# A change to a kernel

A Trainium2 kernel in raw Bass. Each change is traced through the code before it is run; then its result is given, and at the end why.

## The inputs

From the reference program:

~~~python
kernel_name = 'mk_seq_preln_d2_jaxref_r8_7bec94'
~~~

The reference program's inputs, by name, type and shape:

~~~text
L0_attn_hidden_states: float32 [2, 512, 256]
L0_attn_k_cache: float32 [2, 512, 16, 16]
L0_attn_v_cache: float32 [2, 512, 16, 16]
L0_attn_cos: float32 [2, 512, 16]
L0_attn_sin: float32 [2, 512, 16]
L0_attn_Wq: float32 [256, 256]
L0_attn_Wk: float32 [256, 256]
L0_attn_Wv: float32 [256, 256]
L0_attn_Wo: float32 [256, 256]
L0_attn_Wg: float32 [256, 256]
L0_attn_Wb: float32 [256, 16]
L0_attn_conv_wq: float32 [256, 4]
L0_attn_conv_wk: float32 [256, 4]
L0_attn_conv_wv: float32 [256, 4]
L0_attn_norm_w: float32 [16]
L0_ffn_gate_w: float32 [8, 256]
L0_ffn_expert_fc1: float32 [8, 176, 256]
L0_ffn_expert_fc2: float32 [8, 176, 256]
L0_ffn_expert_proj: float32 [8, 256, 176]
L0_ffn_shared_fc1: float32 [704, 256]
L0_ffn_shared_fc2: float32 [704, 256]
L0_ffn_shared_proj: float32 [256, 704]
L0_ffn_shared_gate_w: float32 [1, 256]
L1_attn_Wqkv: float32 [256, 2560]
L1_attn_Wo: float32 [2048, 256]
L1_ffn_gate_w: float32 [16, 256]
L1_ffn_w_gate: float32 [16, 176, 256]
L1_ffn_w_up: float32 [16, 176, 256]
L1_ffn_w_down: float32 [16, 256, 176]
~~~

## The kernel

This version passes the check below. Parts that the changes do not touch are left out, as marked.

~~~python
from contextlib import ExitStack
import numpy as np
import concourse.bass as bass
from concourse import mybir
P = 128
BATCH, SEQ, DIM = 2, 512, 256
TOK = BATCH * SEQ
NT = TOK // P
KD = DIM // P
HALF = TOK // 2
EPS = 1e-5
H0, D0, CONV = 16, 16, 4
CH = 16
NCH = SEQ // CH
HH = P // D0
HQ, HKV, DH = 16, 2, 128
REP = HQ // HKV
THETA = 10000.0
SCALE = 0.08838834764831845
SOFTCAP = 30.0
KT = SEQ // P
P_OFF = [0, 512, 1024, 896]
P_ALL = 1280
MOE = [(8, 2, 176, 704), (16, 6, 176, 0)]
MOE_TILES = [-(-(e * f + s) // P) for e, k, f, s in MOE]
MOE_GATES = [e + (1 if s else 0) for e, k, f, s in MOE]
PIECES = 3
ARENA = 39300
STAGES = ("attn0", "ffn0", "attn1", "ffn1")
F32 = mybir.dt.float32
BF16 = mybir.dt.bfloat16
ALU = mybir.AluOpType
ACT = mybir.ActivationFunctionType
AX = mybir.AxisListType
class Signal:
    def __init__(self, sem):
        self.sem, self.n = sem, 0
    def by(self, instruction, k=1):
        self.n += k
        return instruction.then_inc(self.sem, k)
def build(nc, io):
    ctx = ExitStack()
    with ctx:
        def sb(name, shape, dt=F32):
            return ctx.enter_context(nc.sbuf_tensor(name, shape, dt))
        def sem(name):
            return ctx.enter_context(nc.semaphore(name))
        bank = [ctx.enter_context(nc.psum_tensor(f"bank{i}", [P, 512], F32)) for i in range(8)]
# ... lines 49 to 80 left out
        class Norm:
            def dve(self, dve, arrived):
# ... lines 83 to 91 left out
                for half in range(2):
                    tiles = slice(half * 4, half * 4 + 4)
                    dve.wait_ge(ln_std, half + 1)
                    ln_rs.by(nc.vector.reciprocal(rstd[:, tiles], std[:, tiles]))
# ... lines 96 to 99 left out
            def act(self, act):
                for half in range(2):
                    tiles = slice(half * 4, half * 4 + 4)
                    act.wait_ge(ln_mv.sem, 4 * half + 4)
                    nc.scalar.activation(std[:, tiles], mv[:, tiles, 1], ACT.Sqrt, bias=eps_ln[:]).then_inc(ln_std, 1)
                for q in range(2 * KD):
                    half, k = q // KD, q % KD
                    act.wait_ge(ln_tp, q + 1)
                    nc.scalar.copy(xnT[:, k, half * HALF:(half + 1) * HALF], bank[q][:]).then_inc(ln_xT, 1)
            def pe(self, pe):
                for q in range(2 * KD):
                    half, k = q // KD, q % KD
                    pe.wait_ge(ln_xn, 4 * (half + 1))
                    for j in range(4):
                        mm = nc.tensor.transpose(bank[q][:, j * P:(j + 1) * P],
                                                 xn[:, half * 4 + j, k * P:(k + 1) * P], ident[:])
                    mm.then_inc(ln_tp, 1)
# ... lines 117 to 143 left out
        def _(pool):
            pool.memset(eps_ln[:], EPS).then_inc(s_eps, 1)
            pool.memset(warm[:], 0.0).then_inc(s_eps, 1)
            attn0.pool(pool)
            rest.pool(pool)
        @block.scalar
        def _(act):
            act.wait_ge(s_eps, 2)
            nc.scalar.activation(warm[:, 1:2], warm[:, 0:1], ACT.Sqrt)
            norm.act(act)
            attn0.act(act)
            rest.act(act, attn0)
        @block.tensor
        def _(pe):
            pe.wait_ge(s_id.sem, 16)
            norm.pe(pe)
            attn0.pe(pe)
            rest.pe(pe, attn0)
        @block.vector
        def _(dve):
            norm.dve(dve, s_x)
            attn0.dve(dve)
            rest.dve(dve, attn0)
def make_rest(nc, io, sem, sb, arena, bank, g):
# ... lines 168 to 172 left out
    def at(off, n):
        assert off + n <= ARENA
        return arena[:, off:off + n]
# ... lines 176 to 180 left out
    NGRP, NH = BATCH * HKV, BATCH * HQ
# ... lines 182 to 184 left out
    qr, rt, ru, on, oT = (at(16912 + SEQ * i, SEQ) for i in range(5))
# ... lines 186 to 189 left out
    NW = 4
# ... lines 191 to 194 left out
    class Scratch:
        def __init__(self, s, base):
            E, NE = MOE[s][0], MOE_GATES[s]
            sizes = [4 * E, 4 * E, 12, 4 * NE, 4 * E * E, 4 * E * E]
            offs = [base + sum(sizes[:i]) for i in range(len(sizes))]
            lg, ex, sm, cw, gt, eq = (at(o, n) for o, n in zip(offs, sizes))
            v3 = lambda a, n: a.rearrange("p (t e) -> p t e", e=n)
            self.lg, self.ex, self.cw, self.sm = v3(lg, E), v3(ex, E), v3(cw, NE), sm.rearrange("p (a t) -> p a t", a=3)
            self.gt, self.eq = (a.rearrange("p (t i j) -> p t i j", t=4, i=E) for a in (gt, eq))
            self.gtf, self.eqf = gt, eq
    scr = [Scratch(0, 38276), Scratch(1, 24000)]
    IT, LAST = [], []
    for s in range(2):
        T = MOE_TILES[s]
# ... lines 209 to 217 left out
    F1, F1H1, F1S, F1END = 37, 59, 78, 84
    assert len(IT) == F1END and IT[F0H1][1] == 1 and IT[F1][0] == 1 and IT[F1H1][1] == 1 and IT[F1S][4] == 256
    slot_of = lambda M: IT[M][5] % NW
    loads_of = lambda M: 16 * (IT[M][5] // NW + 1)
    pieces = []
    for s, half, i, c0, n, L in IT:
        E, _, F, _ = MOE[s]
# ... lines 225 to 229 left out
    Y = [[(bank[2], bank[3]), (bank[6], bank[7])], [(bank[0], bank[1]), (bank[6], bank[7])]]
    LN = [(t, 4 + t) for t in range(4)] + [(0, 1), (4, 5), (2, 3), (6, 7)] + [(0, 1), (2, 3), (4, 5), (6, 7)]
    LN_RES = [1, 2, 3, 4, 6, 6, 7, 8, 10, 10, 12, 12]
    LN_OLD = [0, 0, 0, 0, 2, 2, 4, 4, 5, 7, 6, 8]
    LN_BANK = [bank[7], bank[7], bank[6], bank[7], bank[2], bank[3], bank[2], bank[2], bank[2], bank[2], bank[6], bank[7]]
    RT = [(0, 2, bank[6]), (0, 4, bank[6]), (1, 10, bank[2]), (1, 12, bank[6])]
    RT_EXP = [2, 4, 5, 6]
    b_q, b_s, b_o, b_y = bank[2], (bank[3], bank[4], bank[5]), (bank[0], bank[1]), (bank[6], bank[7])
    K_AT, V_AT = {4: 2, 10: 3}, {6: 2, 12: 3}
# ... lines 239 to 259 left out
    cw_dram = nc.dram_tensor("cw_rows", (4, 16, HALF), F32, kind="Internal").ap()
    class Rest:
        def ln_stats(self, dve, e):
            sl = 2 * (e % 4)
            dve.wait_ge(s_xres.sem, LN_RES[e])
            for i, n in enumerate(LN[e]):
                ln_st.by(nc.vector.bn_stats(stats[:, sl + i, :], x_sb[:, n, :]))
            dve.wait_ge(ln_st.sem, ln_st.n)
            for i in range(2):
                ln_mv.by(nc.vector.bn_aggr(mv[:, sl + i, :], stats[:, sl + i, :]))
        def ln_std(self, act, e):
            sl = 2 * (e % 4)
            act.wait_ge(ln_mv.sem, NT + 2 * e + 2)
            nc.scalar.activation(std[:, sl:sl + 2], mv[:, sl:sl + 2, 1], ACT.Sqrt, bias=eps_ln[:]).then_inc(ln_std, 1)
        def ln_norm(self, dve, e):
            sl = 2 * (e % 4)
            dve.wait_ge(ln_std, 2 + e + 1)
            ln_rs.by(nc.vector.reciprocal(rstd[:, sl:sl + 2], std[:, sl:sl + 2]))
            dve.wait_ge(ln_rs.sem, ln_rs.n)
            if LN_OLD[e]:
                dve.wait_ge(ln_tp, 4 + LN_OLD[e])
            for i, n in enumerate(LN[e]):
                nc.vector.tensor_scalar(xn[:, n, :], x_sb[:, n, :], mv[:, sl + i, 0:1], rstd[:, sl + i:sl + i + 1],
                                        ALU.subtract, ALU.mult).then_inc(ln_xn, 1)
        def ln_turn(self, pe, e):
            pe.wait_ge(ln_xn, NT + 2 * e + 2)
            for k in range(KD):
                for i, n in enumerate(LN[e]):
                    mm = nc.tensor.transpose(LN_BANK[e][:, (2 * k + i) * P:(2 * k + i + 1) * P],
                                             xn[:, n, k * P:(k + 1) * P], ident[:])
            mm.then_inc(ln_tp, 1)
        def ln_evac(self, act, e):
            act.wait_ge(ln_tp, 4 + e + 1)
            if e < 4:
                v6 = xnT[:].rearrange("p k (g b u x) -> p k g b u x", g=2, b=BATCH, u=2)
                dst = v6[:, :, e // 2, :, e % 2, :]
                src = LN_BANK[e][:].rearrange("p (k b x) -> p k b x", k=KD, b=BATCH)
            else:
                dst = (xnT2 if e < 8 else xnT[:])[:, :, LN[e][0] * P:(LN[e][0] + 2) * P]
                src = LN_BANK[e][:].rearrange("p (k t) -> p k t", k=KD)
            nc.scalar.copy(dst, src).then_inc(ln_xT, 1)
        def logits(self, pe, r):
            s, need, bk = RT[r]
            NE = MOE_GATES[s]
            pe.wait_ge(ln_xT, 4 + need)
            for l in range(4):
                for k in range(KD):
                    c = r % 2 * HALF + l * P
                    mm = nc.tensor.matmul(bk[:, l * NE:(l + 1) * NE], xnT[:, k, c:c + P], rw[s][:, k, :],
                                          start=(k == 0), stop=(k == KD - 1), skip_group_check=True)
            mm.then_inc(s_lg, 1)
        def step(self, dve, ins):
            s_r.by(ins)
            dve.wait_ge(s_r.sem, s_r.n)
        def route_a(self, dve, r):
            s, _, bk = RT[r]
            E, NE, c = MOE[s][0], MOE_GATES[s], scr[s]
            ps = bk[:, 0:4 * NE].rearrange("p (t e) -> p t e", e=NE)[:, :, 0:E]
            dve.wait_ge(s_lg, r + 1)
            self.step(dve, nc.vector.tensor_reduce(c.sm[:, 0, :], ps, AX.X, ALU.max))
            nc.vector.tensor_tensor(c.lg[:], ps, c.sm[:, 0, :].unsqueeze(2).to_broadcast([P, 4, E]),
                                    ALU.subtract).then_inc(s_sub, 1)
        def exps(self, act, r):
            s, _, bk = RT[r]
            E, NE, c = MOE[s][0], MOE_GATES[s], scr[s]
            act.wait_ge(s_sub, r + 1)
            s_exp.by(nc.scalar.activation(c.ex[:], c.lg[:], ACT.Exp))
            if NE > E:
                s_exp.by(nc.scalar.activation(c.sm[:, 2, :], bk[:, 0:4 * NE].rearrange("p (t e) -> p t e", e=NE)[:, :, E],
                                              ACT.Exp, scale=-1.0))
        def route_b1(self, dve, r):
            s = RT[r][0]
            E, c, step = MOE[s][0], scr[s], self.step
            dve.wait_ge(s_exp.sem, RT_EXP[r])
            step(dve, nc.vector.tensor_reduce(c.sm[:, 0, :], c.ex[:], AX.X, ALU.add))
            step(dve, nc.vector.reciprocal(c.sm[:, 1, :], c.sm[:, 0, :]))
            step(dve, nc.vector.tensor_tensor(c.ex[:], c.ex[:], c.sm[:, 1, :].unsqueeze(2).to_broadcast([P, 4, E]), ALU.mult))
            p_i = c.ex.unsqueeze(3).to_broadcast([P, 4, E, E])
            p_j = c.ex.unsqueeze(2).to_broadcast([P, 4, E, E])
            step(dve, nc.vector.tensor_tensor(c.gt[:], p_j, p_i, ALU.is_gt))
            step(dve, nc.vector.tensor_tensor(c.eq[:], p_j, p_i, ALU.is_equal))
        def route_b2(self, dve, r):
            s = RT[r][0]
            E, c, step = MOE[s][0], scr[s], self.step
            eqf = c.eqf.rearrange("p (t n) -> p t n", t=4)
            step(dve, nc.vector.tensor_tensor(eqf, eqf, tri[s][:].unsqueeze(1).to_broadcast([P, 4, E * E]), ALU.mult))
            step(dve, nc.vector.tensor_tensor(c.gtf, c.gtf, c.eqf, ALU.add))
        def route_b3(self, dve, r):
            s = RT[r][0]
            E, NE, K, c, step = MOE[s][0], MOE_GATES[s], MOE[s][1], scr[s], self.step
            step(dve, nc.vector.tensor_reduce(c.lg[:], c.gt[:], AX.X, ALU.add))
            if r % 2:
                dve.wait_ge(s_ct, r)
            if NE > E:
                step(dve, nc.vector.tensor_scalar(c.sm[:, 2, :], c.sm[:, 2, :], 1.0, None, ALU.add))
                step(dve, nc.vector.reciprocal(c.cw[:, :, E], c.sm[:, 2, :]))
            nc.vector.scalar_tensor_tensor(out=c.cw[:, :, 0:E], in0=c.lg[:], scalar=float(K), in1=c.ex[:],
                                           op0=ALU.is_lt, op1=ALU.mult).then_inc(s_cw, 1)
        def cw_turn(self, pe, r):
            s, _, bk = RT[r]
            pe.wait_ge(s_cw, r + 1)
            for l in range(4):
                mm = nc.tensor.transpose(bk[0:MOE_GATES[s], l * P:(l + 1) * P], scr[s].cw[:, l, :], ident[:])
            mm.then_inc(s_ct, 1)
        def cw_evac(self, act, r):
            s, _, bk = RT[r]
            act.wait_ge(s_ct, r + 1)
            if r >= 2:
                act.wait_ge(s_h, F0H1 if r == 2 else F0END)
            nc.scalar.copy(cwT[0:MOE_GATES[s], r % 2, :], bk[0:MOE_GATES[s], :]).then_inc(s_cwT, 1)
        def load_gu(self, sp, L):
            s = 0 if L < 2 * MOE_TILES[0] else 1
            i = (L if s == 0 else L - 2 * MOE_TILES[0]) % MOE_TILES[s]
            if L >= NW:
                sp.wait_ge(s_pu, LAST[L - NW] + 1)
            sp.dma_start(w_gu[:, L % NW, :], io[f"w_gu{s}"][i]).then_inc(s_gu[L % NW], 16)
        def load_dn(self, sp, L):
            s = 0 if L < 2 * MOE_TILES[0] else 1
            i = (L if s == 0 else L - 2 * MOE_TILES[0]) % MOE_TILES[s]
            if L >= NW:
                sp.wait_ge(s_pd, LAST[L - NW] + 1)
            sp.dma_start(w_dn[:, L % NW, :], io[f"w_dn{s}"][i]).then_inc(s_dn[L % NW], 16)
        def load_cb(self, sp, M):
            s, half, i, c0, n, L = IT[M]
            if i == 0:
                sp.wait_ge(s_cwd, 16 * (2 * s + half + 1))
            if M >= 3:
                sp.wait_ge(s_h, M - 2)
            for a, b, e in pieces[M]:
                src = cw_dram[2 * s + half, e:e + 1, c0:c0 + n].to_broadcast([b - a, n])
                sp.dma_start(cb[a:b, M % 3, 0:n], src).then_inc(s_cb[M % 3], 16)
        def store_cw(self, sp, r):
            NE = MOE_GATES[RT[r][0]]
            sp.wait_ge(s_cwT, r + 1)
            sp.dma_start(cw_dram[r, 0:NE, :], cwT[0:NE, r % 2, :]).then_inc(s_cwd, 16)
        def sp(self, sp, attn0):
# ... lines 396 to 429 left out
            for M in range(F1, F1END):
                L = M - F1 + 2 * MOE_TILES[0]
                if M >= F1 + 3 and L + 1 < len(LAST):
                    self.load_gu(sp, L + 1)
                if M >= F1 + NW and L < len(LAST):
                    self.load_dn(sp, L)
                if M == F1 + 18:
# ... lines 437 to 445 left out
        def pool(self, pool):
            pool.wait_ge(s_const.sem, n_const)
            pool.wait_ge(s_pg, F0H1)
            pool.memset(v[:, :, :, DH:DH + 1], 1.0).then_inc(s_one, 1)
            for n in range(NH):
                pool.wait_ge(s_ex, n + 1)
                for o, gap in ((0, 512), (P_OFF[3], P)):
                    blocks = pr[:, o:o + 2 * gap].rearrange("p (a n) -> p a n", a=2)[:, :, 0:P]
                    nc.gpsimd.tensor_tensor(blocks, blocks, causal_t[:].unsqueeze(1).to_broadcast([P, 2, P]),
                                            ALU.mult).then_inc(s_p, 1)
        def gate_up(self, pe, M, attn0):
            s, half, i, c0, n, L = IT[M]
            A, B = ring(M)
            cols = slice(half * HALF + c0, half * HALF + c0 + n)
            pe.wait_ge(s_gu[slot_of(M)], loads_of(M))
            if i == 0:
# ... lines 462 to 485 left out
        def down(self, pe, M, attn0):
# ... lines 487 to 499 left out
            for j in range(n // P):
                l = c0 // P + j
                mm = nc.tensor.matmul(Y[s][half][l // 2][:, (l % 2) * DIM:(l % 2 + 1) * DIM],
                                      hh[:, M % 3, j * P:(j + 1) * P], w_dn[:, slot_of(M), :],
                                      start=(i == 0 and l % 2 == 0), stop=True, skip_group_check=True)
            mm.then_inc(s_pd, 1)
        def keys(self, pe, grp, dst):
            b, kv = grp // HKV, grp % HKV
            for k in range(KD):
                mm = nc.tensor.matmul(dst[:], wkv[:, kv, 0, k, :], xnT2[:, k, b * SEQ:(b + 1) * SEQ],
                                      start=(k == 0), stop=(k == KD - 1))
            mm.then_inc(s_k, 1)
        def values(self, pe, grp, dst):
            b, kv = grp // HKV, grp % HKV
            for kt in range(KT):
                for k in range(KD):
                    o = b * SEQ + kt * P
                    mm = nc.tensor.matmul(dst[:, kt * DH:(kt + 1) * DH], xnT2[:, k, o:o + P], wkv[:, kv, 1, k, :],
                                          start=(k == 0), stop=(k == KD - 1))
            mm.then_inc(s_v, 1)
        def queries(self, pe, n):
            b = n // HQ
            pe.wait_ge(s_wq[n % 2], 16 * (n // 2 + 1))
            for k in range(KD):
                mm = nc.tensor.matmul(b_q[:], wq[:, n % 2, k, :], xnT2[:, k, b * SEQ:(b + 1) * SEQ],
                                      start=(k == 0), stop=(k == KD - 1))
            mm.then_inc(s_q, 1)
        def project(self, pe, n):
# ... lines 528 to 534 left out
            for t in range(KT):
                mm = nc.tensor.matmul(b_y[t // 2][:, (t % 2) * DIM:(t % 2 + 1) * DIM],
                                      oT[:, t * P:(t + 1) * P], wo[:, n % 2, :],
                                      start=first and t % 2 == 0, stop=True, skip_group_check=True)
            mm.then_inc(s_y, 1)
        def turn(self, pe, n):
            for pair in range(2):
                pe.wait_ge(s_on, n * 2 + 1 + pair)
                for t in range(2):
                    o = (pair * 2 + t) * P
                    mm = nc.tensor.transpose(b_o[pair][:, t * P:(t + 1) * P], on[:, o:o + P], ident[:])
                mm.then_inc(s_tp, 1)
        def pe(self, pe, attn0):
# ... lines 548 to 588 left out
            for n in range(NH):
# ... lines 590 to 609 left out
                for sbank, kts in enumerate([[0], [1, 3], [2]]):
                    if n:
                        pe.wait_ge(s_th, n * 3 - 2 + sbank)
                    for kt in kts:
                        w = SEQ - kt * P
                        o = P_OFF[kt] - 512 * sbank
                        mm = nc.tensor.matmul(b_s[sbank][:, o:o + w], kT[:, grp, kt * P:(kt + 1) * P],
                                              qr[:, kt * P:SEQ], start=True, stop=True, skip_group_check=True)
                    mm.then_inc(s_sc, 1)
                if n:
# ... lines 620 to 671 left out
        def silu(self, act, M):
            n = IT[M][4]
            act.wait_ge(s_pg, M + 1)
            if M >= 2:
                act.wait_ge(s_mu, M - 1)
            nc.scalar.activation(sg[:, M % 2, 0:n], ring(M)[0][:, 0:n], ACT.Silu).then_inc(s_silu, 1)
        def v_evac(self, act, grp, src):
            act.wait_ge(s_v, grp + 1)
            nc.scalar.copy(v[:, grp, :, 0:DH], src[:].rearrange("p (k d) -> p k d", k=KT)).then_inc(s_ve, 1)
# ... lines 681 to 748 left out
        def mul(self, dve, M):
            n = IT[M][4]
            dve.wait_ge(s_silu, M + 1)
            dve.wait_ge(s_pu, M + 1)
            nc.vector.tensor_tensor(tt[:, M % 2, 0:n], sg[:, M % 2, 0:n], ring(M)[1][:, 0:n], ALU.mult).then_inc(s_mu, 1)
            dve.wait_ge(s_mu, M + 1)
            dve.wait_ge(s_cb[M % 3], cb_n[M])
            if M >= 3:
                dve.wait_ge(s_pd, M - 2)
            nc.vector.tensor_tensor(hh[:, M % 3, 0:n], tt[:, M % 2, 0:n], cb[:, M % 3, 0:n], ALU.mult).then_inc(s_h, 1)
        def residual(self, dve, n, src):
            xv = x_sb[:, n:n + 2, :].rearrange("p t c -> p (t c)")
            s_xres.by(nc.vector.tensor_tensor(xv, xv, src[:], ALU.add))
        def rotate(self, dve, name, src, dst):
            hd, r = DH // 2, rot[name]
            if r:
                dve.wait_ge(s_qr, r)
            nc.vector.tensor_tensor(rt[0:hd, :], src[hd:P, :], sinT[hd:P, :], ALU.mult).then_inc(s_rot, 1)
            nc.vector.tensor_tensor(rt[hd:P, :], src[0:hd, :], sinT[0:hd, :], ALU.mult).then_inc(s_rot, 1)
            nc.vector.tensor_tensor(ru, src[:], cosT, ALU.mult).then_inc(s_rot, 1)
            dve.wait_ge(s_rot, 3 * r + 3)
            nc.vector.tensor_tensor(dst, rt, ru, ALU.add).then_inc(s_qr, 1)
        def turned(self, dve, n):
            if n:
                dve.wait_ge(s_y, n)
            for pair in range(2):
                dve.wait_ge(s_tp, n * 2 + 1 + pair)
                nc.vector.tensor_copy(oT[:, pair * 2 * P:(pair + 1) * 2 * P], b_o[pair][:, 0:2 * P]).then_inc(s_oT, 1)
# ... lines 777 to 898 left out
def make_attn0(nc, io, sem, sb, arena, bank, rest, g):
# ... lines 900 to 903 left out
    def at(off, n):
        assert off + n <= ARENA
        return arena[:, off:off + n]
    rt = at(0, 4096).rearrange("p (n h x) -> p n h x", n=NT, h=H0)
    qc = at(4096, 2048).rearrange("p (a t) -> p a t", a=KD)
    kq = at(6144, 4096).rearrange("p (u n) -> p u n", u=8)
    XYW = 2 * 2112
    xyf = at(10240, 2 * XYW)
    XO = 10240 + 2 * XYW
# ... lines 913 to 916 left out
    NP = KD * BATCH * (SEQ + CONV - 1)
    PADW = SEQ + CONV - 1
    pad = [at(XO + 8192 + NP * t, NP).rearrange("p (a b t) -> p a b t", a=KD, b=BATCH) for t in range(3)]
    sq = [at(XO + 8192 + NP * t, 2048).rearrange("p (a t) -> p a t", a=KD) for t in range(2)]
    ftbd = [at(XO + 8192 + 2048 * s, 2048).rearrange("p (h y c r) -> p h y c r", h=8, y=2, c=8) for s in range(3)]
    kbd = [at(XO + 14372 + 2048 * s, 2048).rearrange("p (b c h j) -> p b c h j", b=BATCH, c=8, h=8) for s in range(3)]
    aul = at(XO + 14372, 2048).rearrange("p (j c i) -> p j c i", j=CH, c=8)
    ful = [at(XO + 14372 + 2048 * (1 + y), 2048).rearrange("p (r c j) -> p r c j", r=CH, c=8) for y in range(2)]
# ... lines 925 to 927 left out
    qx = at(XO, 4096).rearrange("p (q t) -> p q t", q=4)
    ub = [w0f[:, 1536 + 512 * s:2048 + 512 * s].rearrange("p (q n) -> p q n", q=4) for s in range(2)]
    ubf = w0f[:, 1536:2560]
    gate = xn
    sh = sb("sh", [P, 4, P])
    hdiag = sb("hdiag", [P, 4, D0])
    seed = w0f[:, 1024:1280]
# ... lines 935 to 945 left out
    FO = XO + 14372
# ... lines 947 to 1017 left out
    K_, Q_, V_, B_, G_ = range(5)
    NFI = 16
    KBP, KBA = range(0, 4), range(4, 8)
    SDD, SDA, SDP = range(0, 3), range(3, 5), range(5, 8)
    uo = [[bank[0], bank[1]], [bank[2], bank[3]]]
    sacc = [bank[4], bank[5]]
    b_xy, b_fin = bank[6], bank[7]
    early = bank[0:4]
    def fi_of(i):
        t, b, hh = i // 4, i // 2 % 2, i % 2
        return t, b, hh
    def xy_bank(i):
        return b_xy if i >= 4 else early[i]
    def xy_at(c, q):
        u, v, e = c // 4 % 2, c // 2 % 2, c % 2
        o = c // 8 % 2 * XYW + v * 2112 + u * 1056 + e * 512 + q * P
        return xyf[:, o:o + P]
    def place_c(c):
        return c // 2 % 2 * 4 + c // 4 * 2 + c % 2
    def xy_to(i, y, v):
        t, b, hh = fi_of(i)
        o = t % 2 * XYW + v * 2112 + 2 * hh * P + b * 64 + 32 * (y ^ v)
        return bass.AP(xyf.tensor, xyf.offset + o, [list(xyf.ap[0]), [P, 2], [528, 4], [1, CH]])
    def xy_x(i):
        t, b, hh = fi_of(i)
        o = t % 2 * XYW + 2 * hh * P + b * 64
        return bass.AP(xyf.tensor, xyf.offset + o, [list(xyf.ap[0]), [P, 2], [2112 + 32, 2], [528, 4], [1, CH]])
    def xy_from(i, y):
        return xy_bank(i)[:].rearrange("p (q y v c i) -> p q y v c i", q=2, y=2, v=2, c=4)[:, :, y, :, :, :]
    class Attn0:
        def __init__(self):
            self.s_ft, self.s_xy, self.s_xyd, self.s_sh, self.s_oe = s_ft, s_xy, s_xyd, s_sh, s_oe
        def sp(self, sp):
            sp.wait_ge(s_qz, 1)
            sp.wait_ge(s_siq, KD)
            for q in range(4):
                for j in range(4):
                    o = q % 2 * 64 + j * D0
                    sp.dma_start(qx[32 * j:32 * j + D0, q, :], qc[o:o + D0, q // 2, :]).then_inc(s_qx, 16)
        def pe(self, pe):
            q = 0
            for t in range(3):
                for b in range(BATCH):
                    if t == 0:
                        pe.wait_ge(ln_xT, KD * (b + 1))
                        if b == 0:
                            pe.wait_ge(s_wk.sem, 16)
                    if t == 1 and b == 0:
                        pe.wait_ge(s_wr.sem, 16)
                    for a in range(KD):
# ... lines 1068 to 1074 left out
            def betas():
                for n in range(NT):
                    for k in range(KD):
                        mm = nc.tensor.matmul(bank[0][:, n * H0:(n + 1) * H0], xnT[:, k, n * P:(n + 1) * P],
                                              w0[:, B_, k, ::D0], start=(k == 0), stop=(k == KD - 1),
                                              skip_group_check=True)
                mm.then_inc(s_b, 1)
            def sums(src, ready, dst, done):
                for a in range(KD):
                    pe.wait_ge(ready, a + 1)
                    for n in range(NT):
                        mm = nc.tensor.matmul(dst[:, n * H0 + a * 8:n * H0 + a * 8 + 8], src[:, a, n * P:(n + 1) * P],
                                              hm8, start=True, stop=True, skip_group_check=True)
                mm.then_inc(done, 1)
            def grams(a, t):
# ... lines 1090 to 1092 left out
                pe.wait_ge(s_siq, a + 1)
                for b in range(BATCH):
                    gi = e * 2 + b
                    if gi >= 4:
# ... lines 1097 to 1099 left out
                    for y, src in enumerate((kc, qc)):
                        for r in range(4):
                            o = b * SEQ + t * P + (r if y == 0 else r % 2 * 2 + r // 2) * 32
                            mm = nc.tensor.matmul(bank[4 + gi % 4][r * 32:(r + 1) * 32, y * 256:(y + 1) * 256],
                                                  src[:, a, o:o + 32],
                                                  kbd[e % 3][:, b, 2 * r:2 * r + 2, :, :].rearrange("p c h j -> p (c h j)"),
                                                  start=True, stop=True, skip_group_check=True)
                    mm.then_inc(s_gr, 1)
            def turn_k(i):
                for j in range(4):
                    m = 4 * i + j
                    n, a = m // 2, m % 2
                    mm = nc.tensor.transpose(bank[1 + i % 2][:, j * P:(j + 1) * P], kc[:, a, n * P:(n + 1) * P], ident[:])
                mm.then_inc(s_kt, 1)
            grams(0, 0)
            grams(0, 1)
            betas()
            sums(sq[0], s_sqk, bank[3], s_ssk)
            grams(0, 2)
            grams(0, 3)
            pe.wait_ge(s_bs, 1)
            for i in range(4):
                grams(1, i)
                if i >= 2:
                    pe.wait_ge(s_rk, i - 1)
                turn_k(i)
            sums(sq[1], s_sqq, bank[0], s_ssq)
            pe.wait_ge(s_w, 5)
            nc.tensor.transpose(bank[3][:, 0:P], wn[:], ident[:]).then_inc(s_wt, 1)
            for i in range(8):
                y, j0 = i // 4, 4 * (i % 4)
                if i == 0:
                    pe.wait_ge(s_cmp, 16)
                if i == 4:
                    pe.wait_ge(s_ua, 1)
                if i > 4:
                    pe.wait_ge(s_ua, i - 3)
                for j in range(4):
                    mm = nc.tensor.transpose(bank[4 + i % 4][:, j * P:(j + 1) * P], comp[:, y, j0 + j, :], ident[:])
                mm.then_inc(s_ut, 1)
            pe.wait_ge(s_one, 1)
            for u in range(8):
                if u == 0:
                    pe.wait_ge(s_uz, 3)
                if u == 1:
                    pe.wait_ge(s_uz, 4)
                if u >= 2:
                    pe.wait_ge(s_kqe, u - 1)
                for a in range(KD):
                    for b in range(BATCH):
                        o = b * SEQ + u * 64
                        mm = nc.tensor.matmul(bank[6 + u % 2][b * 64:(b + 1) * 64, a * 256:(a + 1) * 256],
                                              kc[:, a, o:o + 64], place[:].rearrange("p h x -> p (h x)"),
                                              start=True, stop=True, skip_group_check=True)
                mm.then_inc(s_kqm, 1)
            pe.wait_ge(s_rk, 4)
            pe.wait_ge(s_siv, 2)
            pe.wait_ge(s_w, 6)
            pe.wait_ge(s_wul, 1)
            for i in range(4):
                for j in range(4):
                    m = 4 * i + j
                    n, a = m // 2, m % 2
                    mm = nc.tensor.transpose(bank[i][:, j * P:(j + 1) * P], vc[:, a, n * P:(n + 1) * P], ident[:])
                mm.then_inc(s_vt, 1)
            for i in range(4):
                if i >= 2:
                    pe.wait_ge(s_ge, i - 1)
                for j in range(2):
                    n = 2 * i + j
                    for k in range(KD):
                        mm = nc.tensor.matmul(bank[4 + i % 2][:, j * DIM:(j + 1) * DIM], xnT[:, k, n * P:(n + 1) * P],
                                              w0[:, G_, k, :], start=(k == 0), stop=(k == KD - 1), skip_group_check=True)
                mm.then_inc(s_g, 1)
            for i in range(8):
                y, r0 = i // 4, 4 * (i % 4)
                if i == 0:
                    pe.wait_ge(s_el, 4 * 15 - 1)
                    pe.wait_ge(s_kqe, 8)
                    pe.wait_ge(s_ge, 4)
                if i == 4:
                    pe.wait_ge(s_el, 4 * 15)
                if 4 <= i < 7:
                    pe.wait_ge(s_fta, i - 3)
                if i == 7:
                    pe.wait_ge(s_ftd, 1)
                for r in range(4):
                    mm = nc.tensor.transpose(bank[4 + i % 4][:, r * P:(r + 1) * P],
                                             ful[y][:, r0 + r, :, :].rearrange("p c j -> p (c j)"), ident[:])
                mm.then_inc(s_ft, 1)
            def units(i):
                t, b, hh = fi_of(i)
                n = b * 4 + t
                if i == 0:
                    pe.wait_ge(s_rv, 4)
                    pe.wait_ge(s_fta, 5)
                    pe.wait_ge(s_ftd, 3)
                if i >= 5:
                    pe.wait_ge(s_xyd, i)
                pe.wait_ge(s_sda, i + 1)
                pe.wait_ge(s_sdd, i + 1)
                pe.wait_ge(s_sdp, i + 1)
                for hq in range(2):
                    for h in range(4):
                        mm = nc.tensor.matmul(xy_bank(i)[h * 32:(h + 1) * 32, hq * 256:(hq + 1) * 256],
                                              rt[:, n, hh * 8 + hq * 4 + h, :],
                                              ftbd[i % 3][:, hq * 4 + h, :, :, :].rearrange("p y c r -> p (y c r)"),
                                              start=True, stop=True, skip_group_check=True)
                mm.then_inc(s_xy, 1)
            for i in range(4):
                units(i)
            pe.wait_ge(s_seed, 1)
            for h in range(2):
                nc.tensor.matmul(sacc[h][:, 0:256], ident[:], seed, start=True, stop=False, skip_group_check=True)
            for c in range(NCH):
                t, c8, par, u, s = c // 8, c % 8, c % 2, c // 4, c // 2 % 2
                if c8 == 0:
                    pe.wait_ge(s_xya, 4 * t + 4)
                    pe.wait_ge(s_xyd, 4 * t + 4)
                for h in range(2):
                    pe.wait_ge(s_sh[h], c + 1)
                    if par == 0 and c >= 4:
                        pe.wait_ge(s_oe[h], c // 2 - 1)
                    for j in range(2):
                        hq = 2 * h + j
                        mm = nc.tensor.matmul(uo[h][s][:, j * P:(j + 1) * P],
                                              xy_at(c, hq), sh[:, hq, :],
                                              start=(par == 0 and j == 0), stop=(par == 1), skip_group_check=True)
                    mm.then_inc(s_uo[h], 1)
                if par == 0 and c < 24:
                    units(4 + c // 2)
                if t and c8 == 4:
                    self.fin_turn(pe, t - 1)
                if t and c8 == 5:
                    self.fin_out(pe, t - 1)
                if c in (18, 26):
                    pe.wait_ge(s_xres.sem, t - 1)
                    rest.ln_turn(pe, t - 2)
                if c == 28:
                    pe.wait_ge(s_xya, NFI)
                    pe.wait_ge(s_xyd, NFI)
                    rest.logits(pe, 0)
                if c < NCH - 1:
                    for h in range(2):
                        pe.wait_ge(s_uba[h], c + 1)
                        pe.wait_ge(s_ubd[h], c + 1)
                        for j in range(2):
                            hq = 2 * h + j
                            mm = nc.tensor.matmul(sacc[h][:, j * P:(j + 1) * P], kq[:, u, hq * P:(hq + 1) * P],
                                                  ub[s][:, hq, :], start=False, stop=True, skip_group_check=True)
                        mm.then_inc(s_su[h], 1)
        def fin_turn(self, pe, t):
            pe.wait_ge(s_fy, 2 * t + 2)
            if t:
                pe.wait_ge(s_xres.sem, t)
                pe.wait_ge(ln_xT, 4 + min(t, 2))
            for j in range(4):
                mm = nc.tensor.transpose(b_fin[:, j * P:(j + 1) * P], fsq[:, j * P:(j + 1) * P], ident[:])
            mm.then_inc(s_ftt, 1)
        def fin_out(self, pe, t):
            pe.wait_ge(s_fte, t + 1)
            pe.wait_ge(s_wo, KD)
            for b in range(BATCH):
                for k in range(KD):
                    mm = nc.tensor.matmul(b_fin[:, b * DIM:(b + 1) * DIM], fyt[:, (b * 2 + k) * P:(b * 2 + k + 1) * P],
                                          wo0[:, k, :], start=(k == 0), stop=(k == KD - 1), skip_group_check=True)
            mm.then_inc(s_fo, 1)
        def act(self, act):
            act.wait_ge(s_pz, 3)
            def pads(t):
                for b in range(BATCH):
                    for a in range(KD):
                        q = t * 4 + b * 2 + a
                        act.wait_ge(s_pp, q + 1)
                        nc.scalar.copy(pad[t][:, a, b, CONV - 1:PADW], bank[4 + q % 4][:]).then_inc(s_pe, 1)
            def kb(e):
                a, t = e // 4, e % 4
                if e >= 3:
                    act.wait_ge(s_gr, 2 * (e - 3) + 2)
                for h in KBA:
                    ins = nc.scalar.activation(
                        kbd[e % 3][:, :, :, h, :],
                        kc[:, a, :].rearrange("p (b t c j) -> p b t c j", b=BATCH, t=4, c=8)[:, :, t, :, :],
                        ACT.Copy, scale=hmc(h))
                ins.then_inc(s_kba, 1)
            def cme(gi):
                act.wait_ge(s_gr, gi + 1)
                if gi >= 2:
                    act.wait_ge(s_cmp, gi - 1)
                act.wait_ge(s_w, 1)
                nc.scalar.activation(cmpt[gi % 2],
                                     bank[4 + gi % 4][:].rearrange("p (y e n) -> p y e n", y=2, e=2)[:, :, 0, :],
                                     ACT.Copy, scale=evod[:, 0:1]).then_inc(s_cme, 1)
            def silu_k(a):
                act.wait_ge(s_cv, 12 + 4 * a)
                nc.scalar.activation(kc[:, a, :], kc[:, a, :], ACT.Silu).then_inc(s_sik, 1)
            def silu_q(a):
                act.wait_ge(s_cv, 20 + 4 * a)
                for u in range(2):
                    ins = nc.scalar.activation(
                        qc[:, a, :].rearrange("p (n v u x) -> p n v u x", n=NT, v=2, u=2)[:, :, :, u, :],
                        qpre[:, a, :].rearrange("p (n u v x) -> p n v u x", n=NT, v=2, u=2)[:, :, :, u, :],
                        ACT.Silu)
                ins.then_inc(s_siq, 1)
            def silu_v(a):
                act.wait_ge(s_cvv, 4 * (a + 1))
                nc.scalar.activation(vc[:, a, :], vc[:, a, :], ACT.Silu).then_inc(s_siv, 1)
            pads(0)
            nc.scalar.activation(warm[:, 1:2], warm[:, 0:1], ACT.Silu)
            pads(1)
            silu_k(0)
            silu_k(1)
            act.wait_ge(s_sik, 1)
            kb(0)
            silu_q(0)
            pads(2)
            kb(1)
            silu_q(1)
            act.wait_ge(s_sik, 2)
            for a in range(KD):
                nc.scalar.activation(sq[0][:, a, :], kc[:, a, :], ACT.Square).then_inc(s_sqk, 1)
            kb(2)
            for e in range(8):
                cme(2 * e)
                cme(2 * e + 1)
                if e + 3 < 8:
                    kb(e + 3)
                if e == 1:
                    act.wait_ge(s_siq, 2)
                    for a in range(KD):
                        for u in range(2):
                            ins = nc.scalar.activation(
                                sq[1][:, a, :].rearrange("p (n u v x) -> p n u v x", n=NT, v=2, u=2)[:, :, u, :, :],
                                qc[:, a, :].rearrange("p (n v u x) -> p n v u x", n=NT, v=2, u=2)[:, :, :, u, :],
                                ACT.Square)
                        ins.then_inc(s_sqq, 1)
                if e == 2:
                    act.wait_ge(s_b, 1)
                    nc.scalar.activation(beta[:], bank[0][:, 0:P], ACT.Sigmoid).then_inc(s_bs, 1)
            act.wait_ge(s_wt, 1)
            nc.scalar.copy(wul[:], bank[3][:, 0:P]).then_inc(s_wul, 1)
            for i in range(4):
                act.wait_ge(s_ut, 5 + i)
                if i == 0:
                    act.wait_ge(s_pz, 6)
                for jj in range(4):
                    j = 4 * i + jj
                    ins = nc.scalar.copy(ful[1][:, j:CH, :, j].rearrange("p r c -> p c r"),
                                         bank[4 + i][:, jj * P:(jj + 1) * P].rearrange("p (c r) -> p c r", c=8)[:, :, j:CH])
                ins.then_inc(s_uz, 1)
            for u in range(8):
                act.wait_ge(s_kqm, u + 1)
                nc.scalar.copy(kq[:, u, :], bank[6 + u % 2][:]).then_inc(s_kqe, 1)
                if u == 0:
                    silu_v(0)
                    silu_v(1)
            for i in range(4):
                act.wait_ge(s_g, i + 1)
                nc.scalar.activation(gate[:, 2 * i:2 * i + 2, :].rearrange("p n c -> p (n c)"), bank[4 + i % 2][:],
                                     ACT.Sigmoid).then_inc(s_ge, 1)
            act.wait_ge(s_w, 3)
            nc.scalar.activation(kn[:], rkn[:], ACT.Sqrt).then_inc(s_srk, 1)
            def fte(i):
                y, r0 = i // 4, 4 * (i % 4)
                act.wait_ge(s_ft, i + 1)
                nc.scalar.copy(ftc[:, :, y, r0:r0 + 4].rearrange("p u r -> p r u"),
                               bank[4 + i % 4][:].rearrange("p (r u) -> p r u", r=4)).then_inc(s_fta, 1)
# ... lines 1367 to 1383 left out
            def xye(i):
                act.wait_ge(s_xy, i + 1)
                if i == 0:
                    act.wait_ge(s_sz, 1)
                if i >= 8:
                    act.wait_ge(s_uo[0], 8 * (i // 4 - 1))
                    act.wait_ge(s_uo[1], 8 * (i // 4 - 1))
                nc.scalar.copy(xy_x(i), xy_from(i, 0)).then_inc(s_xya, 1)
# ... lines 1392 to 1397 left out
            for c in range(NCH):
                t, c8, par, u, s = c // 8, c % 8, c % 2, c // 4, c // 2 % 2
                if c < NCH - 1:
                    for h in range(2):
# ... lines 1402 to 1404 left out
                        if c >= 1:
                            act.wait_ge(s_su[h], c)
                        rows = slice(s * 32, s * 32 + 32)
                        src = uo[h][s][rows, 0:256].rearrange("p (j b n) -> p j b n", j=2, b=2)[:, :, 0, :]
                        dst = ub[s][rows, 2 * h:2 * h + 2, 0:64]
                        if par:
                            ins = nc.scalar.activation(dst, src, ACT.Copy, scale=evod[rows, 1:2])
                        else:
                            ins = nc.scalar.copy(dst, src)
                        ins.then_inc(s_uba[h], 1)
                if c == NCH - 1:
                    rest.exps(act, 0)
                if par:
                    for h in range(2):
                        act.wait_ge(s_uo[h], c + 1)
                        if c8 == 1 and t >= 2:
                            act.wait_ge(s_fy, 2 * (t - 2) + 1)
                        for b in range(BATCH):
                            o = b * 64 + (1 - s) * 32
                            pr = c8 // 2
                            ins = nc.scalar.copy(
                                fin[t % 2].rearrange("p (b q n) -> p b q n", b=2, q=4)[pr * 32:pr * 32 + 32, b, 2 * h:2 * h + 2, :],
                                uo[h][s][o:o + 32, 0:256].rearrange("p (j b n) -> p j b n", j=2, b=2)[:, :, b, :])
                        ins.then_inc(s_oe[h], 1)
                if par == 0 and c < 24:
                    xye(4 + c // 2)
                if par == 1 and 5 + c // 2 < NFI:
                    spread(5 + c // 2)
                if t and c8 == 2:
                    self.act_std(act, t - 1)
                if t and c8 == 4:
                    self.act_turn(act, t - 1)
                if c in (16, 24):
# ... lines 1438 to 1442 left out
        def act_std(self, act, t):
            act.wait_ge(s_fss, 2 * t + 2)
            nc.scalar.activation(fst[1], fst[0], ACT.Sqrt).then_inc(s_fsd, 1)
        def act_turn(self, act, t):
            act.wait_ge(s_ftt, t + 1)
            nc.scalar.copy(fyt, b_fin[:]).then_inc(s_fte, 1)
        def pool(self, pool):
# ... lines 1450 to 1457 left out
            for e in range(8):
# ... lines 1459 to 1462 left out
                for h in KBP:
                    ins = nc.gpsimd.tensor_scalar(
                        kbd[e % 3][:, :, :, h, :],
                        kc[:, a, :].rearrange("p (b t c j) -> p b t c j", b=BATCH, t=4, c=8)[:, :, t, :, :],
                        hmc(h), 1.0, ALU.mult, ALU.mult)
                ins.then_inc(s_kbp, 1)
# ... lines 1469 to 1483 left out
            for h in range(4):
                rows = slice(32 * h, 32 * h + 32)
                nc.gpsimd.memset(hdiag[rows, h, :], 1.0)
                for x in range(4):
# ... lines 1488 to 1509 left out
            def finish_sq(t):
                o = fin[t % 2]
                pool.wait_ge(s_oe[0], 4 * t + 4)
                pool.wait_ge(s_oe[1], 4 * t + 4)
                if t:
                    pool.wait_ge(s_ftt, t)
                nc.gpsimd.tensor_tensor(fsq, o, o, ALU.mult).then_inc(s_fsq, 1)
            def finish_y(t):
                o = fin[t % 2]
                pool.wait_ge(s_fri, t + 1)
                ov = o.rearrange("p (n d) -> p n d", d=D0)
                nc.gpsimd.tensor_tensor(fsq.rearrange("p (n d) -> p n d", d=D0), ov,
                                        fst[2].unsqueeze(2).to_broadcast([P, 32, D0]), ALU.mult).then_inc(s_fy, 1)
                pool.wait_ge(s_fy, 2 * t + 1)
                v = fsq.rearrange("p (b c) -> p b c", b=2)
                nc.gpsimd.tensor_tensor(v, v, gate[:].rearrange("p (b t) c -> p b t c", b=2)[:, :, t, :],
                                        ALU.mult).then_inc(s_fy, 1)
            for i in range(NFI):
                spread(i)
                if i >= 8 and i % 4 == 0:
                    finish_sq(i // 4 - 2)
                if i >= 8 and i % 4 == 1:
                    finish_y(i // 4 - 2)
            for t in range(2, 4):
                finish_sq(t)
                finish_y(t)
        def dve(self, dve):
            def tap_op(t, a, tap, xc, sig, base, bs=slice(0, BATCH)):
                src = pad[t][:, a, bs, tap:tap + SEQ]
                dst = xc[:, a, :].rearrange("p (b t) -> p b t", b=BATCH)[:, bs, :]
                w = conv_w[:, t, a, tap:tap + 1]
                if tap == 0:
                    ins = nc.vector.tensor_scalar(dst, src, w, None, ALU.mult)
                else:
                    dve.wait_ge(sig, base + tap)
                    ins = nc.vector.scalar_tensor_tensor(out=dst, in0=src, scalar=w, in1=dst, op0=ALU.mult, op1=ALU.add)
                ins.then_inc(sig, 1)
            dve.wait_ge(s_pz, 3)
            dve.wait_ge(s_cst.sem, g["n_cst"])
            par = headmask[:].rearrange("p (q s x) -> p s q x", s=2, x=D0)[:, :, :, 0]
            for b in range(BATCH):
                for a in range(KD):
                    dve.wait_ge(s_pe, b * 2 + a + 1)
                    for tap in range(CONV):
                        tap_op(0, a, tap, kc, s_cv, 4 * (b * 2 + a), slice(b, b + 1))
            for a in range(KD):
                dve.wait_ge(s_pe, 7 + a)
                for tap in range(CONV):
                    tap_op(1, a, tap, qpre, s_cv, 16 + 4 * a)
            nc.vector.tensor_reduce(evod[:], par, AX.X, ALU.add).then_inc(s_w, 1)
            def cmp_(gi):
                a, t, b = gi // 8, gi // 2 % 4, gi % 2
# ... lines 1562 to 1573 left out
            def rke(i):
                dve.wait_ge(s_kt, i + 1)
                n0 = 2 * i
                nc.vector.tensor_tensor(rt[:, n0:n0 + 2, :, 0:D0].rearrange("p n h d -> p (n h) d"),
                                        bank[1 + i % 2][:].rearrange("p (m d) -> p m d", d=D0),
                                        wz[:, n0 * H0:(n0 + 2) * H0].unsqueeze(2).to_broadcast([P, 32, D0]),
                                        ALU.mult).then_inc(s_rk, 1)
# ... lines 1581 to 1661 left out
            def xye(i):
                t, b, hh = fi_of(i)
                n = b * 4 + t
                dve.wait_ge(s_xya, i + 1)
                if i == 0:
                    dve.wait_ge(s_qx, 16 * 16)
                for v in range(2):
                    o = n * P + v * 64
                    ins = nc.vector.tensor_tensor(xy_to(i, 1, v), xy_from(i, 1)[:, :, v, :, :],
                                                  qx[:, 2 * hh:2 * hh + 2, o:o + 64].rearrange("p q (c i) -> p q c i", c=4),
                                                  ALU.add)
                ins.then_inc(s_xyd, 1)
# ... lines 1674 to 1678 left out
            for h in range(2):
                nc.vector.tensor_copy(sh[:, 2 * h:2 * h + 2, :].rearrange("p q n -> p (q n)"), seed).then_inc(s_sh[h], 1)
            spread(4)
            for c in range(NCH):
                t, c8, par, u, s = c // 8, c % 8, c % 2, c // 4, c // 2 % 2
                if c < NCH - 1:
                    for h in range(2):
# ... lines 1686 to 1688 left out
                        if c >= 1:
                            dve.wait_ge(s_su[h], c)
                        rows = slice(64 + s * 32, 64 + s * 32 + 32)
                        src = uo[h][s][rows, 0:256].rearrange("p (j b n) -> p j b n", j=2, b=2)[:, :, 1, :]
                        dst = ub[s][rows, 2 * h:2 * h + 2, 64:P]
                        if par:
                            ins = nc.vector.tensor_scalar(dst, src, evod[rows, 1:2], None, ALU.mult)
                        else:
                            ins = nc.vector.tensor_copy(dst, src)
                        ins.then_inc(s_ubd[h], 1)
                    for h in range(2):
                        dve.wait_ge(s_su[h], c + 1)
                        dst = sh[:, 2 * h:2 * h + 2, :].rearrange("p q (b n) -> p (q b) n", b=2)
                        nc.vector.tensor_tensor(dst, sacc[h][:, 0:256].rearrange("p (x n) -> p x n", x=4),
                                                hdiag[:].rearrange("p h d -> p (h d)").unsqueeze(1).to_broadcast([P, 4, 64]),
                                                ALU.mult).then_inc(s_sh[h], 1)
                if par == 0 and c < 24:
                    xye(4 + c // 2)
                if par == 1 and 5 + c // 2 < NFI:
                    spread(5 + c // 2)
                if t and c8 == 1:
                    self.fin_ss(dve, t - 1)
                if t and c8 == 2:
                    self.fin_ri(dve, t - 1)
                if t and c8 == 6:
                    self.fin_res(dve, t - 1)
                if c in (15, 23):
# ... lines 1716 to 1720 left out
        def fin_ss(self, dve, t):
            dve.wait_ge(s_fsq, t + 1)
            nc.vector.tensor_reduce(fst[2], fsq.rearrange("p (n d) -> p n d", d=D0), AX.X, ALU.add).then_inc(s_fss, 1)
            dve.wait_ge(s_fss, 2 * t + 1)
            nc.vector.scalar_tensor_tensor(out=fst[0].rearrange("p (b h) -> p b h", b=2),
                                           in0=fst[2].rearrange("p (b h) -> p b h", b=2), scalar=1.0 / D0,
                                           in1=qn[:].rearrange("p (b t h) -> p b t h", b=2, t=4)[:, :, t, :],
                                           op0=ALU.mult, op1=ALU.add).then_inc(s_fss, 1)
        def fin_ri(self, dve, t):
            dve.wait_ge(s_fsd, t + 1)
            nc.vector.reciprocal(fst[2], fst[1]).then_inc(s_fri, 1)
        def fin_res(self, dve, t):
            dve.wait_ge(s_fo, t + 1)
            v = x_sb[:].rearrange("p (b t) c -> p b t c", b=2)[:, :, t, :]
            s_xres.by(nc.vector.tensor_tensor(v, v, b_fin[:].rearrange("p (b c) -> p b c", b=2), ALU.add))
    return Attn0()
def layouts(inp):
    f = lambda n: np.asarray(inp[n])
    out = {}
    def tiles_of_rows(w):
        pad = -w.shape[0] % P
        w = np.concatenate([w, np.zeros((pad, DIM), w.dtype)])
        return w.reshape(-1, P, KD, P).transpose(0, 3, 2, 1)
# ... lines 1744 to 1752 left out
    for s in range(2):
        if f"ffn{s}" not in STAGES:
            continue
        E, K, F, S = MOE[s]
        NE, T = MOE_GATES[s], MOE_TILES[s]
# ... lines 1758 to 1769 left out
    same = p[:, None] // D0 == p[None, :] // D0
# ... lines 1771 to 1785 left out
    if "attn0" in STAGES:
# ... lines 1787 to 1792 left out
        out["norm_w"] = np.tile(f("L0_attn_norm_w"), HH)[:, None]
    return {n: np.ascontiguousarray(a) for n, a in out.items()}
def kernel(**inputs):
    import concourse.bacc as _bacc
    from concourse.bass_utils import run_bass_kernel_spmd as _run
    nc = _bacc.Bacc("TRN2", target_bir_lowering=False, num_devices=1)
    arrays = layouts(inputs)
    io = {n: nc.dram_tensor(f"in_{n}", a.shape, mybir.dt.from_np(a.dtype), kind="ExternalInput").ap()
          for n, a in arrays.items()}
    io["out"] = nc.dram_tensor("out_x", (P, NT, DIM), F32, kind="ExternalOutput").ap()
    build(nc, io)
    r = _run(nc, [{f"in_{n}": a for n, a in arrays.items()}], core_ids=[0])
    got = r.results[0]["out_x"]
    return got.transpose(1, 0, 2).reshape(BATCH, SEQ, DIM)
~~~

## The check

Each version is built for the chip and then run in the instruction-level simulator with its race detector on. The run must end, and the outputs must be finite and agree with the reference within bounds. A version can fail by a data race, a semaphore race, a deadlock, NaN or inf, wrong values, a read of memory that it has not written, or a refusal by the build. The simulator fills memory that was never written with NaN and refuses most reads of bytes that still belong to an earlier tile.

## Change 1, to the kernel above

~~~diff
--- before.py
+++ after.py
@@ -1222,9 +1222,11 @@
                         pe.wait_ge(s_oe[h], c // 2 - 1)
                     for j in range(2):
                         hq = 2 * h + j
-                        mm = nc.tensor.matmul(uo[h][s][:, j * P:(j + 1) * P],
-                                              xy_at(c, hq), sh[:, hq, :],
-                                              start=(par == 0 and j == 0), stop=(par == 1), skip_group_check=True)
+                        for b in range(BATCH):
+                            o = slice(b * 64, b * 64 + 64)
+                            mm = nc.tensor.matmul(uo[h][s][o, j * P + b * 64:j * P + b * 64 + 64],
+                                                  xy_at(c, hq)[:, o], sh[:, hq, o],
+                                                  start=(par == 0 and j == 0), stop=(par == 1), skip_group_check=True)
                     mm.then_inc(s_uo[h], 1)
                 if par == 0 and c < 24:
                     units(4 + c // 2)
@@ -1245,8 +1247,11 @@
                         pe.wait_ge(s_ubd[h], c + 1)
                         for j in range(2):
                             hq = 2 * h + j
-                            mm = nc.tensor.matmul(sacc[h][:, j * P:(j + 1) * P], kq[:, u, hq * P:(hq + 1) * P],
-                                                  ub[s][:, hq, :], start=False, stop=True, skip_group_check=True)
+                            for b in range(BATCH):
+                                o = slice(b * 64, b * 64 + 64)
+                                mm = nc.tensor.matmul(sacc[h][:, j * P + b * 64:j * P + b * 64 + 64],
+                                                      kq[o, u, hq * P:(hq + 1) * P], ub[s][o, hq, o],
+                                                      start=False, stop=True, skip_group_check=True)
                         mm.then_inc(s_su[h], 1)
         def fin_turn(self, pe, t):
             pe.wait_ge(s_fy, 2 * t + 2)
~~~

### Trace

1. The diff, hunk by hunk.
 - Hunk 1 is in `Attn0.pe`, the first matmul group of chunk `c`. Each `[128,128]` product into `uo[h][s]` (banks 0 to 3) becomes two. Each has 64 output partitions and 64 output columns, reads `xy_at(c, hq)[:, o]` and `sh[:, hq, o]`, and keeps the flags. `s_uo[h]` still gets one increment, on the last matmul.
 - Hunk 2 is the state update. Each `[128,128]` product into `sacc[h]` (banks 4 and 5) becomes two 64-column products. They contract over `kq[o, u, ...]` and `ub[s][o, hq, o]`, 64 partitions each. `s_su[h]` still gets one increment, on the last matmul.

2. Hunk 1, shapes. `xy_at` returns `xyf[:, o:o + P]`, which is 128 by 128, so `[:, o]` is a 128-row, 64-column stationary operand. `sh[:, hq, o]` is 128 by 64.
 For b=0 the output is partitions 0-63, columns `j*128` to `j*128+63`. For b=1 it is partitions 64-127, columns `j*128+64` to `j*128+127`. These are the diagonal blocks of the old product, with the same contraction over 128. The output starts, 0 and 64, are legal column tile starts.

3. Does anything read the off-diagonal blocks, which are no longer written?
 - ACT reads `uo[h][s][rows, 0:256]` with rows `s*32` to `s*32+31` and `[:, :, 0, :]`, so b=0 columns on partitions below 64.
 - DVE reads rows `64 + s*32` onward with `[:, :, 1, :]`, so b=1 columns on partitions 64 and up.
 - The output copy reads partitions `b*64 + (1-s)*32` with `[:, :, b, :]`: 32-63 or 0-31 for b=0, 96-127 or 64-95 for b=1.
 All three stay in the diagonal blocks, so the printed readers miss nothing.

4. Do the start flags still work when two matmuls carry `start=True`? Take c=0, h=0.
 - j=0, b=0 starts, clears quadrants 0 and 1 of bank 0, and writes columns 0-63.
 - j=0, b=1 starts, clears quadrants 2 and 3, and writes columns 64-127.
 - j=1, b=0 has no start. Its columns 128-191 have clear bits in quadrants 0 and 1, so it overwrites. j=1, b=1 does the same at columns 192-255 in quadrants 2 and 3.
 At c=1 (par=1, s=0, the same bank) all four find set bits and accumulate. c=2 and c=3 use bank 1; c=4 returns to bank 0 after `pe.wait_ge(s_oe[h], c // 2 - 1)`, value 1. The last pair, c=30 and 31, has s=1 and behaves alike. The PSUM accumulation rules of the Trainium skill make the clear per bank and quadrant, so the second start does not harm the first block.

5. Concurrency in hunk 1. The two matmuls use all 128 rows and differ in column tile. The Trainium skill's PSUM page lets different column tiles write one bank at the same time on disjoint partitions. The one `s_uo[h]` increment on the last matmul stands for all four, because matmuls complete in program order. That hunk closes.

6. Hunk 2, values. Old: `sacc[:, j, b block]` gained the sum over 128 partitions of `kq * ub[s][:, hq, b block]`. The printed writers of `ub` in this loop are ACT on rows `s*32` with columns `0:64`, and DVE on rows `64 + s*32` with columns `64:P`. Both land within the diagonal blocks.
 New: b=0 sums partitions 0-63 and b=1 sums partitions 64-127. If the off-diagonal parts of `ub` are zero, the sums agree. The clearing of `ub` is in left-out lines. The old product read those parts in full, and the layout fits only zeros there, so the values appear to match.

7. Does the accumulation in `sacc` survive? The seed matmul writes columns 0-255 on all quadrants with start, setting every bit. Each new matmul has `start=False` and adds to its own 64 columns over all 128 output partitions. `sh` is then made from all 256 columns, each updated once per chunk. The count of `s_su[h]` after chunk c is c+1, as `dve.wait_ge(s_su[h], c + 1)` expects.

8. Which array tiles does hunk 2 use? For b=0 both operands start at partition 0 with K=64, so the row tile is rows 0-63. For b=1 both start at partition 64, so it is rows 64-127. Both operands agree in start partition, so the operand form is legal. The outputs both start at partition 0 and cover all four quadrants.
 Take c=0, h=0:
 - j=0, b=0: row tile 0, bank 4, columns 0-63.
 - j=0, b=1: row tile 64, bank 4, columns 64-127.
 - j=1, b=0: row tile 0, bank 4, columns 128-191.
 - j=1, b=1: row tile 64, bank 4, columns 192-255.
 No wait stands between any of them.

9. Does queue order keep these writes apart? The tensor engine page says matmuls on distinct row groups run concurrently, about 4 ns apart. A 64-column matmul streams for longer than that, so the first is still writing when the second begins. Completion in order does not remove the overlap.
 The PSUM page says different row tiles may not access the same bank at once, that software must synchronise them, and that such writes into one bank and quadrant raise `PSUM_COLLISION` at four or more fp32 columns. Here it is 64 columns. Disjoint columns do not help, since bank and quadrant are what collide.

10. Does a semaphore close it? `pe.wait_ge(s_uba[h], c + 1)` and `pe.wait_ge(s_ubd[h], c + 1)` stand before the j loop, and `mm.then_inc(s_su[h], 1)` stands after it. Nothing is inside. The pattern occurs at c=0, at c=15 and at c=30, in banks 4 and 5. The printed small-tile matmuls elsewhere (`units`, the `place` products, the grams) use the full 128 rows and split only the output partitions, so they keep to column tiles.

11. Weighing. Hunk 1 holds in values, flags and readers. Hunk 2 holds in values and counts but puts unordered writes from two row tiles into one bank, first met at chunk 0. Whether the race detector models row tiles on one engine is the remaining doubt. The forecast is a PSUM bank conflict between the b=0 and b=1 matmuls into `sacc[h]`.

Verdict before the run: it fails with a data race (chance of passing: 35 in 100).

### Result

The version failed with a data race.

~~~text
PsumBankConflict: PSUM bank conflict (core 0): PE WRITE(bank4) and the earlier PE WRITE(bank4) both use PSUM bank 4, partitions 0-31, and nothing orders them: the earlier instruction is PE instruction #412 and engine PE is only synchronized with PE instructions through #399. PSUM collision: two Tensor Engine matmuls from different row tiles (stationary operands at SBUF partitions 0 and 64, tiling mode 64x128) write the same PSUM bank quadrant (partitions 0-127 and 0-127) without ordering. The PE array runs different row tiles of one tiling mode concurrently; on trn2 this is NRT error 1004 (PSUM_COLLISION) at 4 or more fp32 columns per matmul and silently wrong sums at 1-2 columns.
Prior Instruction I-2853 :  PE Matmult wait:S[a0_ubd0]>=1 out=[dt.float32@bank4_set:[[512, 128], [1, 64]]] in=[dt.float32@w0_set+1536:[[2560, 64], [1, 64]], dt.float32@arena_set+6144:[[39300, 64], [1, 128]]] start_tensor_calc=False stop_tensor_calc=True tile_size=(64, 128) tile_position=(0, 0) 
Current Instruction I-2854 :  PE Matmult out=[dt.float32@bank4_set+64:[[512, 128], [1, 64]]] in=[dt.float32@w0_set+165440:[[2560, 64], [1, 64]], dt.float32@arena_set+2521344:[[39300, 64], [1, 128]]] start_tensor_calc=False stop_tensor_calc=True tile_size=(64, 128) tile_position=(64, 0) 
~~~

## Why change 1 failed

Another version passed the same check. Against the failing version:

~~~diff
--- before.py
+++ after.py
@@ -1247,11 +1247,8 @@
                         pe.wait_ge(s_ubd[h], c + 1)
                         for j in range(2):
                             hq = 2 * h + j
-                            for b in range(BATCH):
-                                o = slice(b * 64, b * 64 + 64)
-                                mm = nc.tensor.matmul(sacc[h][:, j * P + b * 64:j * P + b * 64 + 64],
-                                                      kq[o, u, hq * P:(hq + 1) * P], ub[s][o, hq, o],
-                                                      start=False, stop=True, skip_group_check=True)
+                            mm = nc.tensor.matmul(sacc[h][:, j * P:(j + 1) * P], kq[:, u, hq * P:(hq + 1) * P],
+                                                  ub[s][:, hq, :], start=False, stop=True, skip_group_check=True)
                         mm.then_inc(s_su[h], 1)
         def fin_turn(self, pe, t):
             pe.wait_ge(s_fy, 2 * t + 2)
~~~

The fault is in the state update. With `for b in range(BATCH)`, the operands `kq[o, u, hq * P:(hq + 1) * P]` and `ub[s][o, hq, o]` start at partition 0 for b=0 and at partition 64 for b=1. The contraction therefore runs in two row tiles, printed as `tile_size=(64, 128)` with positions (0, 0) and (64, 0).

Both write `sacc[h]`, here bank 4, on all 128 partitions: columns 0-63, then 64-127. I-2853 waits for `a0_ubd0` >= 1, which is c=0, h=0, j=0. I-2854 follows with no wait, and `s_su[h]` is incremented only after the j loop.

The message states the rule, and the Trainium skill's PSUM page agrees: unordered writes from different row tiles of one tiling mode into one bank and quadrant collide, and disjoint columns do not help.

The repair restores one matmul per `hq` over `kq[:, u, ...]` and `ub[s][:, hq, :]`. It uses all 128 rows, so no second row tile exists. This is a cure. The uo split stays in the passing version: its operands use all 128 rows, and its outputs lie on disjoint partitions.

A chip would be harmed: the skill reports error 1004 measured at four or more fp32 columns, and each matmul here has 64. This kernel on a chip: not run.

The trace in hindsight. The forecast was right. Steps 8 to 10 decided it: row tiles at 0 and 64, one bank, no wait inside the j loop. The printed instructions match the first two matmuls listed in step 8.

Step 7 is false at the end of the loop. It says "each updated once per chunk" and "after chunk c is c+1", but `if c < NCH - 1` leaves out c=31, so `s_su[h]` ends at 31. This has no bearing on the fault.

Step 6 rested on left-out lines for the zeros in `ub`. The failing run does not test them. The pass fits the narrower products of hunk 1 but still multiplies full `ub`.

The doubt in step 11, whether the detector models row tiles on one engine, is settled: it does.

To carry over. When a matmul's contraction is split by partition range, check whether the pieces fall in different row tiles and write the same PSUM bank and quadrant with no wait between them. Splitting only the output partitions, with all 128 rows contracted, makes column tiles, which may share a bank on disjoint partitions.
